# A change to a kernel

A Trainium2 kernel in raw Bass. Each change is traced through the code before it is run; then its result is given, and at the end why.

## The inputs

From the reference program:

~~~python
kernel_name = 'mk_decoder_preln_d1_seqx_r2_9cd521'
~~~

The reference program's inputs, by name, type and shape:

~~~text
x: float32 [2, 2048, 512]
ctx_1024: float32 [2, 77, 512]
mask_BxS2_ik0: int32 [2, 77]
L0_attn_Wq: float32 [1024, 512]
L0_attn_Wk: float32 [1024, 512]
L0_attn_Wv: float32 [1024, 512]
L0_attn_Wo: float32 [512, 1024]
L0_attn_rel_bias: float32 [32, 16]
L0_xattn_Wq: float32 [512, 512]
L0_xattn_bq: float32 [512]
L0_xattn_Wk: float32 [512, 512]
L0_xattn_bk: float32 [512]
L0_xattn_Wv: float32 [512, 512]
L0_xattn_bv: float32 [512]
L0_xattn_Wo: float32 [512, 512]
L0_xattn_bo: float32 [512]
L0_ffn_routing_token: float32 [512]
L0_ffn_gamma_light: float32 [512]
L0_ffn_w1_light: float32 [512, 256]
L0_ffn_b1_light: float32 [256]
L0_ffn_w2_light: float32 [256, 512]
L0_ffn_b2_light: float32 [512]
L0_ffn_gamma_heavy: float32 [512]
L0_ffn_w1_heavy: float32 [512, 2048]
L0_ffn_b1_heavy: float32 [2048]
L0_ffn_w2_heavy: float32 [2048, 512]
L0_ffn_b2_heavy: float32 [512]
~~~

## The kernel

This version passes the check below. Parts that the changes do not touch are left out, as marked.

~~~python
from contextlib import ExitStack
import concourse.bass as bass
from concourse import mybir
F32 = mybir.dt.float32
F32R = mybir.dt.float32r
I32 = mybir.dt.int32
U32 = mybir.dt.uint32
ALU = mybir.AluOpType
ACT = mybir.ActivationFunctionType
AX = mybir.AxisListType
P = 128
NB, S, D = 2, 2048, 512
H, DK = 16, 64
INNER = H * DK
KT = D // P
# ... lines 16 to 25 left out
RT = 512
# ... lines 27 to 36 left out
def segments(step):
    qb, kt = divmod(step, NT)
    near = near_columns(step)
    if near is None:
# ... lines 41 to 63 left out
def attention(nc, io, scr):
    with ExitStack() as c:
        def sb(name, shape, dt=F32):
            return c.enter_context(nc.sbuf_tensor(name, shape, dt))
# ... lines 68 to 101 left out
        x_in = c_q[:, 0:2 * D].rearrange("p (a d) -> p a d", d=D)
        xn = c_q[:, 2 * D:4 * D].rearrange("p (a d) -> p a d", d=D)
# ... lines 104 to 109 left out
        ps = c.enter_context(nc.psum_tensor("ps", [P, 8, 512], F32))
# ... lines 111 to 116 left out
        names = """const_ready consts_in bias_max bias_table bias_mm bias_stored wv_in wv_hi wv_lo stat
# ... lines 118 to 121 left out
            ctx_raw ctx near_tab held ctx_stored zeros lead""".split()
# ... lines 123 to 154 left out
        def _(pool):
# ... lines 156 to 171 left out
            def context(n, qb):
                pool.wait_ge(s["recip_in"], 64 * n + 32 * qb + 32)
                pool.wait_ge(s["ctx_raw"], 2 * n + qb + 1)
                pool.tensor_tensor(ctx_out[:], ctx_out[:], sums[:], ALU.mult).then_inc(s["ctx"], 1)
            def head(n, k, side):
                carry, own, nxt, prep = parts(n)
                if prep:
                    pool.wait_ge(s["w_hi"], n + 3)
                    pool.tensor_tensor(w_lo[:], w_in[:], w_hi[:].bitcast(F32), ALU.subtract).then_inc(s["w_split"], 1)
                if not own:
                    return
                for st in range(STEPS):
# ... lines 184 to 192 left out
                    if kt == 1:
                        past(pool, s["sum_out"], 2 * n + qb - 1)
                        pool.tensor_tensor(acc[:, qb, :], probs[:, (st - 1) % PT_RING, :], pr, ALU.add).then_inc(s["summed"], 2)
                    else:
                        pool.wait_ge(s["summed"], n * STEPS + st)
                        pool.tensor_tensor(acc[:, qb, :], acc[:, qb, :], pr, ALU.add).then_inc(s["summed"], 1)
# ... lines 199 to 201 left out
        def _(sp):
# ... lines 203 to 207 left out
            for n in s["xn_stored"] + s["vstored"]:
                sp.sem_inc(n, 1)
# ... lines 210 to 214 left out
            def norms(b, batch):
                for t in range(NT):
                    if b or t >= 2:
                        sp.wait_ge(s["xn"], b * NT + t - 1)
                    sp.dma_start(x_in[:, t % 2, :], x_rows[batch * NT + t]).then_inc(s["x_in"][t % 2], 16)
# ... lines 220 to 233 left out
            for q in range(BLOCKS):
                sp.sem_inc(s["xn_ready"][q], 32)
            def guard(m, side, half):
                sp.wait_ge(s["neg_ready"], 2 * m + half + 1)
                sp.sem_inc(s["held"], 1)
# ... lines 239 to 258 left out
            def divisors(n, qb):
# ... lines 260 to 264 left out
                sp.sem_inc(s["held"], 1)
# ... lines 266 to 276 left out
            def xn_block(tb, reload):
# ... lines 278 to 282 left out
                else:
                    sp.sem_inc(s["xn_ready"][tb], 32)
            def head(n, side, h_next=None, h_weights=None, reload=False):
# ... lines 286 to 292 left out
                if h_weights is not None:
# ... lines 294 to 301 left out
                if h_weights is not None:
# ... lines 303 to 305 left out
                if h_weights is not None:
# ... lines 307 to 310 left out
                if h_weights is not None:
# ... lines 312 to 334 left out
        def _(pe):
# ... lines 336 to 339 left out
            with pe.Fori(0, NB) as b:
# ... lines 341 to 348 left out
                def values(t):
# ... lines 350 to 353 left out
                    for half in range(2):
# ... lines 355 to 357 left out
                        for at, (k, i, j) in enumerate(TERMS):
                            mm = pe.matmul(ps[:, 2 + v % 4, :], xs[i][:, k, t * P:(t + 1) * P],
                                           (wv_hi, wv_lo)[j][:, k, half * 512:(half + 1) * 512],
                                           start=at == 0, stop=at == len(TERMS) - 1)
# ... lines 362 to 480 left out
        def _(act):
            act.wait_ge(s["bias_mm"], 1)
            act.wait_ge(s["bias_max"], 1)
            act.activation(rtab, ps[0:H, MX, :], ACT.Identity, bias=rconst[:, 2:3]).then_inc(s["bias_table"], 1)
            act.wait_ge(s["wv_in"], 16)
            act.copy(wv_hi, wv_in).then_inc(s["wv_hi"], 1)
            with act.Fori(0, NB) as b:
                def hi(t):
# ... lines 489 to 492 left out
                    act.copy(xn_hi[:, :, t * P:(t + 1) * P], ps[:, t % 2, :].rearrange("p (k n) -> p k n", k=KT)).then_inc(s["xhi"], 1)
                def vout(t):
                    g = b * NT + t
                    act.wait_ge(s["vstored"][t % 2], b * (8 * NT) + 16 * (t // 2) + 1)
                    for half in range(2):
                        act.wait_ge(s["vps"], 2 * g + half + 1)
                        act.copy(v_out[:, t % 2, half * 512:(half + 1) * 512], ps[:, 2 + (2 * t + half) % 4, :]).then_inc(s["vout"], 1)
# ... lines 500 to 503 left out
                for t in range(NT + 1):
                    if t < NT:
                        hi(t)
# ... lines 507 to 509 left out
            def split_w(m):
                act.wait_ge(s["w_in"], 16 * (m + 1))
                past(act, s["proj"], 4 * m)
                act.copy(w_hi[:], w_in[:]).then_inc(s["w_hi"], 1)
            def take_out(m, tb):
# ... lines 515 to 519 left out
                act.copy(c_q[0:64, cols].bitcast(F32R), ps[0:64, proj_bank(m, tb), :]).then_inc(s["q_hi"], 1)
            def keys_out(m, tb):
                bank = proj_bank(m, tb)
                act.copy(c_d[64:128, LOOKBACK + tb * 512:LOOKBACK + (tb + 1) * 512], ps[64:128, bank, :]).then_inc(s["k_own"], 1)
                act.copy(c_k[0:64, tb * 512:(tb + 1) * 512].bitcast(F32R), ps[64:128, bank, :]).then_inc(s["k_hi"], 1)
            def step_hi(m, tb):
                act.wait_ge(s["step"], 4 * m + tb + 1)
                act.copy(c_d[0:64, LOOKBACK + tb * 512:LOOKBACK + (tb + 1) * 512].bitcast(F32R), ps[0:64, proj_bank(m, tb), :]).then_inc(s["step_hi"], 1)
            def sums_out(n, qb):
                act.wait_ge(s["summ"], 2 * n + qb + 1)
                past(act, s["ctx"], 2 * n + qb)
                act.copy(sums[:, 0:QUARTER], ps[:, PB, 0:QUARTER]).then_inc(s["sum_out"], 1)
            def values_out(n, qb):
                act.wait_ge(s["pved"], n * STEPS + NT * (qb + 1))
                past(act, s["ctx_stored"], 32 * (2 * n + qb))
                act.copy(ctx_out[:], ps[:, PV, :]).then_inc(s["ctx_raw"], 1)
            def exp(n, k, side, st):
# ... lines 537 to 544 left out
                for a, z, which in segments(st):
                    if which == "near":
                        ins = act.activation(probs[:, st % PT_RING, a:z], near_s[:, st % 2, 0:z - a], ACT.Exp)
                    else:
                        bias = {"before": far_bias[:, side, 1:2], "after": far_bias[:, side, 0:1]}[which]
                        ins = act.activation(probs[:, st % PT_RING, a:z], sc[:, a:z], ACT.Exp, bias=bias)
# ... lines 551 to 593 left out
        def _(dve):
# ... lines 595 to 598 left out
            dve.tensor_scalar(rconst[:, 0:2], rb_t[:, FAR_AFTER:BUCKETS:BUCKETS // 2], rconst[:, 2:3], None, ALU.add).then_inc(s["bias_table"], 1)
            dve.wait_ge(s["wv_hi"], 1)
            dve.tensor_tensor(wv_lo, wv_in, wv_hi.bitcast(F32), ALU.subtract).then_inc(s["wv_lo"], 1)
            with dve.Fori(0, NB) as b:
                def stat(t):
# ... lines 604 to 607 left out
                    dve.sem_inc(s["held"], 1)
                    dve.bn_aggr(moments[:, t % 2, :], stats[:, t % 2, :]).then_inc(s["moment"], 1)
                    dve.wait_ge(s["moment"], g + 1)
                    dve.tensor_scalar(rstd[:, t % 2, 0:1], moments[:, t % 2, 1:2], EPS, None, ALU.add).then_inc(s["rstd1"], 1)
                def norm(t):
# ... lines 613 to 616 left out
                    dve.tensor_scalar(xn[:, t % 2, :], x_in[:, t % 2, :], moments[:, t % 2, 0:1], rstd[:, t % 2, 1:2],
                                      ALU.subtract, ALU.mult).then_inc(s["xn"], 1)
                def lo(t):
                    g = b * NT + t
                    dve.wait_ge(s["xhi"], g + 1)
                    dve.tensor_tensor(xn_lo[:, :, t * P:(t + 1) * P], ps[:, t % 2, :].rearrange("p (k n) -> p k n", k=KT),
                                      xn_hi[:, :, t * P:(t + 1) * P].bitcast(F32), ALU.subtract).then_inc(s["xlo"], 1)
# ... lines 624 to 626 left out
                for t in range(NT):
# ... lines 628 to 631 left out
                    lo(t)
# ... lines 633 to 635 left out
            def largest(n, side, g, pair):
                late, qt = max_tile(g)
                m = n + 1 if late else n
                at = NT * 2 * m + 2 * qt + pair
                dve.wait_ge(s["maxed"], at + 1)
# ... lines 641 to 647 left out
            def near(n, k, side, st):
# ... lines 649 to 655 left out
                dve.tensor_tensor(near_s[:, st % 2, 0:z - a], sc, near_bias[:, side, j0:j0 + z - a], ALU.add).then_inc(s["biased"], 1)
            def queries_low(m, tb):
                cols = slice(tb * 512, (tb + 1) * 512)
                dve.wait_ge(s["q_hi"], 4 * m + tb + 1)
                dve.tensor_tensor(c_q[64:128, cols].bitcast(F32R), ps[0:64, proj_bank(m, tb), :], c_q[0:64, cols], ALU.subtract).then_inc(s["q_lo"], 1)
            def step(m, tb):
# ... lines 662 to 664 left out
                dve.tensor_tensor(ps[0:64, bank, :], ps[64:128, bank, :], c_d[64:128, tb * 512:(tb + 1) * 512], ALU.subtract).then_inc(s["step"], 1)
            def step_lo(m, tb):
                cols = slice(tb * 512, (tb + 1) * 512)
                dve.wait_ge(s["step_hi"], 4 * m + tb + 1)
                dve.tensor_tensor(c_k[64:128, cols].bitcast(F32R), ps[0:64, proj_bank(m, tb), :], c_d[0:64, LOOKBACK + tb * 512:LOOKBACK + (tb + 1) * 512],
                                  ALU.subtract).then_inc(s["step_lo"], 1)
# ... lines 671 to 710 left out
                    if g == LAST_MAX and own:
                        guards(n, 1)
                    if g in RECIP_GROUPS:
                        qb = RECIP_GROUPS[g]
                        if own if qb == 0 else carry:
                            reciprocals(n if qb == 0 else n - 1, qb)
            heads(dve, head)
            reciprocals(NH - 1, 1)
    return all_of(s)
def all_of(s):
    return [x for v in s.values() for x in (v if isinstance(v, tuple) else (v,))]
TB = 4
NTILES = NB * NT
NBLK = NTILES // TB
CD, CL, CH, CK = 512, 77, 16, 32
CM = CD // P
HPT = P // CK
LIGHT = 256
LM = LIGHT // P
MASKED = -1e20
AGES = 4
def middle(nc, io, scr):
    with ExitStack() as c:
        def sb(name, shape, dt=F32):
            return c.enter_context(nc.sbuf_tensor("m_" + name, shape, dt))
        def sem(name):
            return nc.alloc_semaphore("m_" + name)
        wo = sb("wo", [P, INNER // P, D])
        wo_hi, wo_lo = (sb(n, [P, INNER // P, D], F32R) for n in ("wo_hi", "wo_lo"))
        ctx_hi, ctx_lo = (sb(n, [P, 2, INNER // P, P], F32R) for n in ("ctx_hi", "ctx_lo"))
        wq2, wk2, wv2, wo2 = (sb(n, [P, KT, CD]) for n in ("wq2", "wk2", "wv2", "wo2"))
        bq, bk = sb("bq", [P, CM]), sb("bk", [P, CM])
        bo, b2, route = (sb(n, [P, D]) for n in ("bo", "b2", "route"))
        bv = sb("bv", [CL, CD])
        enc = sb("enc", [P, NB, KT, CL])
        mask_i = sb("mask_i", [P, NB, CL], I32)
        keep, drop = sb("keep", [P, NB, CL]), sb("drop", [P, NB, CL])
        k2 = sb("k2", [P, NB, CM, HPT * CL])
# ... lines 749 to 770 stand in the diff
        ident = sb("ident", [P, P])
        ps = c.enter_context(nc.psum_tensor("m_ps", [P, 8, 512], F32))
# ... lines 773 to 779 stand in the diff
        block = c.enter_context(nc.Block())
        rows_in = io["x"].rearrange("b (t p) d -> (b t) p d", p=P)
        scr_ctx = scr["ctx"].rearrange("b h e s -> b (h e) s").rearrange("b (k p) (t s) -> b t p k s", p=P, s=P)
        scr_r3 = scr["r3"].rearrange("(j p) d -> j p d", p=P)
        scr_xb = scr["xb"].rearrange("(j p) d -> j p d", p=P)
        scr_t3 = scr["t3"].rearrange("a p k (j n) -> a j p k n", n=P)
        LOADS_KV = [(wk2, "wk2"), (wv2, "wv2"), (bk, "bk")]
        LOADS_1 = [(wo, "wo"), (wq2, "wq2"), (bq, "bq")]
        LOADS_2 = [(wo2, "wo2")]
        ROWS_1 = [(bo, "bo")]
        ROWS_2 = [(b2, "b2l"), (route, "route")]
        N_KV = 16 * (len(LOADS_KV) + 3)
        N_1 = 16 * (len(LOADS_1) + len(ROWS_1))
        N_2 = 16 * (len(LOADS_2) + len(ROWS_2))
        def known(count):
            return not isinstance(count, int) or count > 0
        def iterations(engine, iteration):
            for j in range(2 * TB):
                iteration(j, j % TB, lambda age, j=j: age <= j, True)
            with engine.Fori(2, NBLK - 1) as i:
                for a in range(TB):
                    iteration(i * TB + a, a, lambda age: True, True)
            for j in range(NTILES - TB, NTILES + AGES - 1):
                iteration(j, j % TB, lambda age, j=j: j - age < NTILES, j + 1 < NTILES)
        def loaded(j, a):
            return (j - a) * 8 + 16 * (a // 2 + 1)
        def stored_before(tile, a):
            return (tile - a % 2) * 8
        @block.sync
        def _(sp):
            for dst, name in LOADS_KV:
                sp.dma_start(dst[:], io[name]).then_inc(s["weights_kv"], 16)
            sp.dma_start(enc[:], io["enc"].rearrange("b p k c -> p b k c")).then_inc(s["weights_kv"], 16)
            sp.dma_start(mask_i[:], io["mask"].partition_broadcast(P)).then_inc(s["weights_kv"], 16)
            sp.dma_start(bv[:], io["bv"].partition_broadcast(CL)).then_inc(s["weights_kv"], 16)
            for t in range(2):
                sp.dma_start(ctx[:, t, :, :], scr_ctx[0, t]).then_inc(s["ctx_in"][t], 16)
                sp.dma_start(x[:, t, :], rows_in[t]).then_inc(s["x_in"][t], 16)
# ... lines 818 to 825 left out
            def iteration(j, a, here, more):
                side, other = a % 2, 1 - a % 2
                if here(0) and (not isinstance(j, int) or j + 2 < NTILES):
                    sp.wait_ge(s["ctx_lo"], j + 1)
                    sp.dma_start(ctx[:, side, :, :], scr_ctx[(j + 2) // NT, (j + 2) % NT]).then_inc(s["ctx_in"][side], 16)
                if here(3):
                    sp.wait_ge(s["r3"], j - 2)
                    sp.dma_start(scr_r3[j - 3], r3[:, other, :]).then_inc(s["r3_stored"][other], 16)
                    if a == 2:
                        sp.dma_start(scr["s"][(j - 6) // TB], sdot[:]).then_inc(s["s_stored"], 16)
                    sp.wait_ge(s["xb2"], j - 2)
                if more and (not isinstance(j, int) or j > 0):
                    sp.dma_start(x[:, (a + 1) % 4, :], rows_in[j + 1]).then_inc(s["x_in"][other], 16)
                if here(3):
                    sp.wait_ge(s["t3_lo"], j - 2)
                    sp.dma_start(scr_t3[0, j - 3], t3_hi[:, other, :, :].bitcast(F32)).then_inc(s["t3_stored"][other], 16)
                    sp.dma_start(scr_t3[1, j - 3], t3_lo[:, other, :, :].bitcast(F32)).then_inc(s["t3_stored"][other], 16)
                if here(2):
                    sp.wait_ge(s["xb2"], j - 1)
# ... lines 845 to 852 left out
        def _(pool):
            pool.memset(expo[:], -0.5)
            pool.memset(k2[:], 0.0).then_inc(s["zero"], 1)
# ... lines 856 to 860 left out
            for b in range(NB):
                pool.wait_ge(s["k2"], b + 1)
                for m in range(CM):
                    keys = k2[:, b, m, :].rearrange("p (h c) -> p h c", c=CL)
                    ins = pool.tensor_tensor(keys, keys, keep[:, b, :].unsqueeze(1).to_broadcast([P, HPT, CL]), ALU.mult)
                ins.then_inc(s["k2_kept"], 1)
# ... lines 867 to 869 left out
            def context_lo(j, a):
                pool.wait_ge(s["ctx_hi"], j + 1)
                pool.tensor_tensor(ctx_lo[:, a % 2, :, :], ctx[:, a % 2, :, :], ctx_hi[:, a % 2, :, :].bitcast(F32), ALU.subtract).then_inc(s["ctx_lo"], 1)
            def iteration(j, a, here, more):
                if here(3):
                    pool.wait_ge(s["sq1"], j - 2)
                    pool.tensor_tensor(sq[:, 1:2], sq[:, 1:2], expo[:], ALU.pow).then_inc(s["sq2"], 1)
                if more:
                    context_lo(j + 1, a + 1)
                if a == 2 and here(2):
                    pool.wait_ge(s["v2"], NB)
                    if known(j - 2):
                        pool.wait_ge(s["o2mm"], j - 2)
                        pool.sem_inc(s["held_pool"], 1)
                    pool.tensor_copy(v2_now[:], v2[:, (j - 2) // NT, :]).then_inc(s["v2_now"], 1)
                if here(0):
                    pool.wait_ge(s["ep1"], j + 1)
                    pool.tensor_tensor(rs[:, 0:1], rs[:, 0:1], expo[:], ALU.pow).then_inc(s["pw1"], 1)
                    pool.wait_ge(s["pw1"], j + 1)
                    if known(j):
                        pool.wait_ge(s["xn1"], j)
                    pool.sem_inc(s["held_pool"], 1)
                    pool.tensor_scalar(shift[:, 0:1], rs[:, 0:1], mom[:, 0, 0:1], -1.0, ALU.mult, ALU.mult).then_inc(s["sh1"], 1)
                    if known(j - 3):
                        pool.wait_ge(s["xb_stored"][a % 2], (j - a % 2) * 8 - 16)
                    pool.tensor_tensor(xb[:, a, :], x[:, a, :], bo[:], ALU.add).then_inc(s["xb1"], 1)
                if here(2):
                    pool.wait_ge(s["ep2"], j - 1)
                    pool.tensor_tensor(rs[:, 1:2], rs[:, 1:2], expo[:], ALU.pow).then_inc(s["pw2"], 1)
                    pool.wait_ge(s["pw2"], j - 1)
                    if known(j - 2):
                        pool.wait_ge(s["xn3"], j - 2)
                    pool.sem_inc(s["held_pool"], 1)
                    pool.tensor_scalar(shift[:, 1:2], rs[:, 1:2], mom[:, 1, 0:1], -1.0, ALU.mult, ALU.mult).then_inc(s["sh2"], 1)
                    pool.tensor_tensor(xb[:, (a + 2) % 4, :], x[:, (a + 2) % 4, :], b2[:], ALU.add).then_inc(s["xb2"], 1)
            context_lo(0, 0)
            iterations(pool, iteration)
        @block.tensor
        def _(pe):
            pe.wait_ge(s["weights_kv"], N_KV)
            pe.wait_ge(s["const"], 1)
            for b in range(NB):
                if b:
                    pe.wait_ge(s["k2"], b)
                for m in range(CM):
                    for k in range(KT):
                        mm = pe.matmul(ps[:, m, 0:CL], wk2[:, k, m * P:(m + 1) * P], enc[:, b, k, :], start=k == 0, stop=k == KT - 1)
                mm.then_inc(s["k2mm"], 1)
                if b:
                    pe.wait_ge(s["v2"], b)
                for k in range(KT):
# ... lines 921 to 927 stand in the diff
                    pe.wait_ge(s["p"], j - 1)
                for m in (2 * pair, 2 * pair + 1):
                    if m == 0 and known(j - 3):
                        pe.wait_ge(s["t3_lo"], j - 3)
                    if m == 1 and known(j - 2):
                        pe.wait_ge(s["x2"], j - 2)
                    if m >= 2:
                        pe.wait_ge(s["pt"], (j - 2) * CM + m - 1)
                    for hh in range(HPT):
                        mm = pe.transpose(ps[0:CL, TP + m % 2, hh * P:(hh + 1) * P], e[:, a % 2, m * HPT + hh, :], ident[:])
# ... lines 938 to 944 stand in the diff
                for m in (2 * pair, 2 * pair + 1):
# ... lines 946 to 952 stand in the diff
                if here(0):
                    pe.wait_ge(s["ctx_lo"], j + 1)
                    if not here(1):
                        pe.wait_ge(s["wo_lo"], 1)
                    if known(j):
                        pe.wait_ge(s["x1"], j)
                    terms = [(k, part, w) for k in range(INNER // P) for part, w in ((ctx_hi, wo_hi), (ctx_hi, wo_lo), (ctx_lo, wo_hi))]
                    for at, (k, part, w) in enumerate(terms):
                        mm = pe.matmul(ps[:, WO, :], part[:, a % 2, k, :], w[:, k, :], start=at == 0, stop=at == len(terms) - 1)
                    mm.then_inc(s["wo"], 1)
                for pair in range(CM // 2):
                    if here(2):
                        probs_turned(j, a, pair)
                    if here(1):
                        energies(j, a, pair)
                if here(2):
                    pe.wait_ge(s["pt"], (j - 1) * CM)
                    pe.wait_ge(s["v2_now"], (j - 2 - (a - 2) % 4) // 4 + 1)
                    if known(j - 2):
                        pe.wait_ge(s["o2_lo"], j - 2)
                    for m in range(CM):
                        for hh in range(HPT):
                            h = m * HPT + hh
                            mm = pe.matmul(ps[CK * hh:CK * hh + CK, PV, m * P:(m + 1) * P], v2_now[:, h * CK:(h + 1) * CK], pt[:, h, :],
                                           start=True, stop=True)
                    mm.then_inc(s["o2mm"], 1)
                if here(3):
                    pe.wait_ge(s["r3"], j - 2)
                    if known(j - 3):
                        pe.wait_ge(s["t3_lo"], j - 3)
                    for k in range(KT):
                        mm = pe.transpose(ps[:, ROWS, k * P:(k + 1) * P], r3[:, 1 - a % 2, k * P:(k + 1) * P], ident[:])
                    mm.then_inc(s["rt"], 1)
# ... lines 986 to 992 stand in the diff
                if here(2):
                    pe.wait_ge(s["o2_hi"], j - 1)
                    if not here(3):
                        pe.wait_ge(s["wo2_lo"], 1)
                    terms = [(k, part, w) for part, w in ((o2_hi, wo2_hi), (o2_hi, wo2_lo), (o2_lo, wo2_hi)) for k in range(CM)]
                    for at, (k, part, w) in enumerate(terms):
                        if at == 2 * CM:
                            pe.wait_ge(s["o2_lo"], j - 1)
                        mm = pe.matmul(ps[:, WO2, :], part[:, k, :], w[:, k, :], start=at == 0, stop=at == len(terms) - 1)
                    mm.then_inc(s["w2mm"], 1)
                if here(0):
                    pe.wait_ge(s["turned1"], j + 1)
                    for m in range(CM):
                        for k in range(KT):
                            mm = pe.matmul(ps[:, Q2, m * P:(m + 1) * P], wq2[:, k, m * P:(m + 1) * P], turned1[:, k, :], start=k == 0, stop=k == KT - 1)
                    mm.then_inc(s["q2mm"], 1)
            iterations(pe, iteration)
        @block.scalar
        def _(act):
            act.wait_ge(s["weights_kv"], N_KV)
            act.wait_ge(s["zero"], 1)
            for b in range(NB):
                act.wait_ge(s["k2mm"], b + 1)
                for m in range(CM):
                    for hh in range(HPT):
                        r = slice(CK * hh, CK * hh + CK)
                        ins = act.activation(k2[r, b, m, hh * CL:(hh + 1) * CL], ps[r, m, 0:CL], ACT.Identity, bias=bk[r, m:m + 1])
# ... lines 1020 to 1025 stand in the diff
                for m in (2 * pair, 2 * pair + 1):
                    act.wait_ge(s["tp"], (j - 2) * CM + m + 1)
                    if m == 0 and known(j - 2):
                        act.wait_ge(s["o2mm"], j - 2)
                    act.copy(pt[:, HPT * m:HPT * (m + 1), :], ps[0:CL, TP + m % 2, :].rearrange("p (k n) -> p k n", n=P)).then_inc(s["pt"], 1)
            def context_hi(j, a):
                act.wait_ge(s["ctx_in"][a % 2], (j - a) * 8 + 16 * (a // 2 + 1))
                if known(j - 1):
                    act.wait_ge(s["wo"], j - 1)
                act.copy(ctx_hi[:, a % 2, :, :], ctx[:, a % 2, :, :]).then_inc(s["ctx_hi"], 1)
            def iteration(j, a, here, more):
                if here(3):
                    act.wait_ge(s["sh2"], j - 2)
                    if known(j - 4):
                        act.wait_ge(s["r3"], j - 4)
                    act.activation(xn3[:, 1 - a % 2, :], x[:, (a + 1) % 4, :], ACT.Identity, bias=shift[:, 1:2], scale=rs[:, 1:2]).then_inc(s["xn3"], 1)
                    act.wait_ge(s["xn3"], j - 2)
# ... lines 1043 to 1049 stand in the diff
                    probs_out(j, 0)
                    probs_out(j, 1)
                if here(0):
# ... lines 1053 to 1059 stand in the diff
                        act.wait_ge(s["w2mm"], j - 2)
                    act.copy(o2_hi[:], ps[:, PV, :].rearrange("p (m n) -> p m n", n=P)).then_inc(s["o2_hi"], 1)
                if here(3):
                    act.wait_ge(s["rt"], j - 2)
                    if known(j - 4):
                        act.wait_ge(s["t3_stored"][1 - a % 2], 2 * stored_before(j - 3, a + 1))
                    act.copy(t3_hi[:, 1 - a % 2, :, :], ps[:, ROWS, :].rearrange("p (k n) -> p k n", n=P)).then_inc(s["t3_hi"], 1)
                if here(0):
# ... lines 1068 to 1074 stand in the diff
                    act.activation(et, et, ACT.Exp, scale=CK ** -0.5).then_inc(s["ex"], 1)
                if here(0):
                    act.wait_ge(s["q2mm"], j + 1)
# ... lines 1078 to 1084 stand in the diff
        def _(dve):
            dve.wait_ge(s["weights_kv"], N_KV)
            dve.tensor_scalar(keep[:], mask_i[:], 0.0, None, ALU.not_equal).then_inc(s["mask1"], 1)
            dve.wait_ge(s["mask1"], 1)
            dve.tensor_scalar(drop[:], keep[:], -MASKED, MASKED, ALU.mult, ALU.add).then_inc(s["mask1"], 1)
            for b in range(NB):
                dve.wait_ge(s["v2mm"], b + 1)
# ... lines 1092 to 1097 stand in the diff
                st, mo, ep = (("st1", "mo1", "ep1"), ("st2", "mo2", "ep2"))[side]
                dve.bn_stats(stats[:, side, :], x[:, ring, :]).then_inc(s[st], 1)
                dve.wait_ge(s[st], count)
                if known(count - 1):
                    dve.wait_ge(s[("xn1", "xn3")[side]], count - 1)
                dve.sem_inc(s["held"], 1)
                dve.bn_aggr(mom[:, side, :], stats[:, side, :]).then_inc(s[mo], 1)
                dve.wait_ge(s[mo], count)
                dve.tensor_scalar(rs[:, side:side + 1], mom[:, side, 1:2], EPS, None, ALU.add).then_inc(s[ep], 1)
            def iteration(j, a, here, more):
                et = e[:, 1 - a % 2, :, :]
                out, ring_3 = 1 - a % 2, (a + 1) % 4
                if here(3):
                    dve.wait_ge(s["xn3"], j - 2)
                    if known(j - 3):
# ... lines 1113 to 1122 stand in the diff
                    dve.tensor_tensor(x[:, a, :], ps[:, WO, :], x[:, a, :], ALU.add).then_inc(s["x1"], 1)
                    dve.wait_ge(s["x1"], j + 1)
                    moments(a, 0, j + 1)
                if here(3):
                    dve.wait_ge(s["sq2"], j - 2)
                    if known(j - 4):
                        dve.wait_ge(s["r3_stored"][out], stored_before(j - 3, a + 1))
                    dve.tensor_scalar(r3[:, out, :], xn3[:, out, :], sq[:, 1:2], float(D) ** 0.5, ALU.mult, ALU.mult).then_inc(s["r3"], 1)
                if here(1):
                    dve.wait_ge(s["emm"], j)
                    if known(j - 2):
                        dve.wait_ge(s["tp"], (j - 2) * CM)
                    masked = drop[:, (j - 1) // NT, :].unsqueeze(1).to_broadcast([P, CH, CL])
                    dve.tensor_tensor(et, scores_ps.rearrange("p (h c) -> p h c", c=CL), masked, ALU.add).then_inc(s["e1"], 1)
                    dve.wait_ge(s["e1"], j)
                if here(2):
                    dve.wait_ge(s["o2_hi"], j - 1)
                    if known(j - 2):
                        dve.wait_ge(s["w2mm"], j - 2)
                    dve.tensor_tensor(o2_lo[:], ps[:, PV, :].rearrange("p (m n) -> p m n", n=P), o2_hi[:].bitcast(F32), ALU.subtract).then_inc(s["o2_lo"], 1)
                if here(1):
                    dve.tensor_reduce(mx[:], et, AX.X, ALU.max).then_inc(s["mx"], 1)
                    dve.wait_ge(s["mx"], j)
                    dve.tensor_tensor(et, et, mx[:].unsqueeze(2).to_broadcast([P, CH, CL]), ALU.subtract).then_inc(s["e2"], 1)
                if here(3):
                    dve.wait_ge(s["t3_hi"], j - 2)
                    dve.tensor_tensor(t3_lo[:, out, :, :], ps[:, ROWS, :].rearrange("p (k n) -> p k n", n=P),
                                      t3_hi[:, out, :, :].bitcast(F32), ALU.subtract).then_inc(s["t3_lo"], 1)
                if here(2):
                    ring = (a + 2) % 4
                    dve.wait_ge(s["w2mm"], j - 1)
                    dve.wait_ge(s["xb1"], j - 1)
                    dve.tensor_tensor(x[:, ring, :], ps[:, WO2, :], xb[:, ring, :], ALU.add).then_inc(s["x2"], 1)
                    dve.wait_ge(s["x2"], j - 1)
                    moments(ring, 1, j - 1)
                if here(1):
                    dve.wait_ge(s["ex"], j)
                    dve.tensor_reduce(sm[:], et, AX.X, ALU.add).then_inc(s["sm"], 1)
                    dve.wait_ge(s["sm"], j)
                    dve.reciprocal(sm[:], sm[:]).then_inc(s["rc"], 1)
                    dve.wait_ge(s["rc"], j)
                    dve.tensor_tensor(et, et, sm[:].unsqueeze(2).to_broadcast([P, CH, CL]), ALU.mult).then_inc(s["p"], 1)
# ... lines 1165 to 1168 left out
HT = NUM_HEAVY // P
N_ITERS, K_ROUTE, ROUTE_EPS = 50, 8.0, 0.1
LOWEST_EXP = -87.33654
LEVEL_BITS, LEVELS = 6, 5
# ... lines 1173 to 1175 left out
HIDDEN = [(ch, m, at) for ch in range(NCHUNK) for m in range(LM) for at in range(len(HIDDEN_TERMS))]
# ... lines 1177 to 1183 left out
def hidden_done(i):
    last = len(HIDDEN_TERMS) - 1
    return [ch * LM + m for ch, m, at in hidden_of(i) if at == last]
# ... lines 1187 to 1192 left out
def routed(nc, io, scr, out, index):
    with ExitStack() as c:
        def sb(name, shape, dt=F32):
            return c.enter_context(nc.sbuf_tensor("r_" + name, shape, dt))
# ... lines 1197 to 1199 left out
        w2 = sb("w2", [P, HM, D])
        hidden = w2[:, :, :].rearrange("p (m a) d -> p m (a d)", m=LM)
        gamma, b1 = sb("gamma", [P, KT]), sb("b1", [P, HM])
        b2 = sb("b2", [P, D])
# ... lines 1204 to 1210 left out
        dif, ex = sb("dif", [P, NB, NT]), sb("ex", [P, NB, NT])
# ... lines 1212 to 1227 left out
        r3 = sb("r3", [P, NB, HT, D])
        y = sb("y", [P, NB, HT, D])
# ... lines 1230 to 1235 left out
        wl2 = sb("wl2", [P, LM, D])
# ... lines 1237 to 1239 left out
        ps = c.enter_context(nc.psum_tensor("r_ps", [P, 8, 512], F32))
        s = {n: sem(n) for n in """weights const zero s_in m1 m2 m3 gam low dif ex mm total logs neg_a arg kept sc1 sc score w
# ... lines 1242 to 1289 left out
        def _(pool):
# ... lines 1291 to 1299 left out
            for k in range(KT):
                ins = pool.tensor_scalar(wl1[:, k, :], wl1[:, k, :], gamma_l[:, k:k + 1], None, ALU.mult)
# ... lines 1302 to 1305 left out
            pool.tensor_tensor(wl1_lo[:], wl1, wl1_hi[:].bitcast(F32), ALU.subtract).then_inc(s["wl1_lo"], 1)
            for b in range(NB):
                pool.wait_ge(s["index"], b + 1)
                for t in range(HT):
                    pool.indirect_dma_start(r3[:, b, t, :], None, scr["r3"], bass.IndirectOffsetOnAxis(index[b][t][:, 0:1], 0)).then_inc(s["gathered"][b], 16)
# ... lines 1311 to 1321 left out
        def _(pe):
            pe.wait_ge(s["const"], 1)
            def hidden_mm(ch, m, at):
                q = ch * LM + m
                if at == 0:
# ... lines 1327 to 1332 left out
                k, part, w = HIDDEN_TERMS[at]
                mm = pe.matmul(ps[:, 1 + q % 3, :], (wl1_hi, wl1_lo)[w][:, k, m * P:(m + 1) * P], t3[:, ch % 2, part, k, :],
                               start=at == 0, stop=at == len(HIDDEN_TERMS) - 1)
                if at == len(HIDDEN_TERMS) - 1:
# ... lines 1337 to 1344 left out
            for i in range(N_ITERS):
                pe.wait_ge(s["ex"], i + 1)
                pe.matmul(ps[:, 0, 0:NB * NT], ones[:], ex[:].rearrange("p b t -> p (b t)"), start=True, stop=True).then_inc(s["mm"], 1)
                for ch, m, at in hidden_of(i):
                    hidden_mm(ch, m, at)
# ... lines 1350 to 1387 left out
            for b in range(NB):
                for t in range(HT):
# ... lines 1390 to 1397 left out
                    for k in range(KT):
                        mm = pe.transpose(ps[:, t % 2, k * P:(k + 1) * P], r3[:, b, t, k * P:(k + 1) * P], ident[:])
# ... lines 1400 to 1415 left out
        def _(act):
            act.preload_act_table_set("natural_log_exp_and_others")
            for i in range(N_ITERS):
                act.wait_ge(s["dif"], i + 1)
                act.activation(ex[:], dif[:], ACT.Exp, scale=1.0 / ROUTE_EPS).then_inc(s["ex"], 1)
                act.wait_ge(s["total"], i + 1)
                act.activation(logs[:], total[:], ACT.Ln, scale=1.0 / K_ROUTE).then_inc(s["logs"], 1)
                if i == GELU_AFTER:
                    act.wait_ge(s["light_in"], N_LIGHT)
                    for q in range(NCHUNK * LM):
                        part = hidden[:, q % LM, q // LM * TOKENS:(q // LM + 1) * TOKENS]
                        act.wait_ge(s["hidden"], q + 1)
                        act.activation(part, part, ACT.Gelu, bias=bl1[:, q % LM:q % LM + 1]).then_inc(s["gelu_l"], 1)
            act.wait_ge(s["arg"], 1)
            act.activation(ex[:], dif[:], ACT.Exp, scale=1.0 / ROUTE_EPS).then_inc(s["sc1"], 1)
            act.wait_ge(s["bc"], 1)
            act.copy(rows[:], ps[:, 4:8, :].rearrange("p a n -> p (a n)")).then_inc(s["bcr"], 1)
            act.wait_ge(s["weights"], N_LOADS)
            for b in range(NB):
                for t in range(HT):
                    act.wait_ge(s["tr"], HT * b + t + 1)
                    act.copy(turned[:, :, t * P:(t + 1) * P], ps[:, t % 2, :].rearrange("p (k n) -> p k n", k=KT)).then_inc(s["trt"], 1)
# ... lines 1438 to 1440 left out
                for m in range(HM):
                    act.wait_ge(s["gmm"], HM * b + m + 1)
                    act.activation(gelu[:, m, :], ps[:, 2 + m % 4, :], ACT.Gelu, bias=b1[:, m:m + 1]).then_inc(s["g"], 1)
        @block.vector
        def _(dve):
# ... lines 1446 to 1458 left out
            def light_out(j):
# ... lines 1460 to 1463 left out
                dve.tensor_tensor(light[:, j % 4, :], ps[:, 4 + j % 4, :], xb[:, j % 4, :], ALU.add).then_inc(s["light"], 1)
            for i in range(N_ITERS):
                dve.tensor_tensor(low[:], s_max[:], neg_a[:].unsqueeze(2).to_broadcast([P, NB, NT + 1]), ALU.min).then_inc(s["low"], 1)
                dve.wait_ge(s["low"], i + 1)
                dve.tensor_tensor(dif[:], low[:, :, 0:NT], spread(low[:, :, NT]), ALU.subtract).then_inc(s["dif"], 1)
# ... lines 1469 to 1473 left out
                dve.tensor_reduce(total[:], ps[:, 0, 0:NB * NT].rearrange("p (b t) -> p b t", b=NB), AX.X, ALU.add).then_inc(s["total"], 1)
                dve.wait_ge(s["logs"], i + 1)
                dve.scalar_tensor_tensor(neg_a[:], logs[:], ROUTE_EPS, low[:, :, NT], ALU.mult, ALU.add).then_inc(s["neg_a"], 1)
                dve.wait_ge(s["neg_a"], i + 1)
            dve.tensor_tensor(low[:, :, 0:NT], s_max[:, :, 0:NT], spread(neg_a[:]), ALU.subtract).then_inc(s["kept"], 1)
# ... lines 1479 to 1484 left out
            dve.tensor_tensor(score[:], ex[:], kept[:], ALU.mult).then_inc(s["score"], 1)
# ... lines 1486 to 1488 left out
            dve.tensor_scalar(weight[:], score[:], -1.0, 1.0, ALU.mult, ALU.add).then_inc(s["w"], 1)
            dve.wait_ge(s["w"], 1)
            dve.wait_ge(s["weights"], N_LOADS)
            dve.tensor_tensor(what[:, :, :, 1], score[:], weight[:], ALU.add)
            for b in range(NB):
                dve.tensor_scalar(what[:, b, :, 0], tokens[:], float(b * S), None, ALU.add)
            for lv in range(LEVELS):
                shift = LEVEL_BITS * (LEVELS - 1 - lv)
# ... lines 1497 to 1500 left out
                dve.tensor_scalar(hits[:], rows[:], level[:].bitcast(F32), 0.0, ALU.is_ge, ALU.add,
                                  accum_out=count[:]).then_inc(s["cnt"], 1)
# ... lines 1503 to 1507 left out
                dve.tensor_scalar(found[:], ps[:, 0, 0:1], 1.0, -1.0, ALU.mult, ALU.add).then_inc(s["f1"], 1)
                dve.wait_ge(s["f1"], lv + 1)
                dve.tensor_scalar(level[:], found[:], shift, None, ALU.logical_shift_left).then_inc(s["f2"], 1)
# ... lines 1511 to 1526 left out
            dve.tensor_reduce(need[:], tot(1), AX.X, ALU.add).then_inc(s["r1"], 1)
            for b in range(NB):
                ins = dve.tensor_tensor_scan(run[:, b, :], ps[:, 2, b * NT:(b + 1) * NT], zeros[:, b, :], 0.0, ALU.add, ALU.add)
            ins.then_inc(s["r1"], 1)
            dve.wait_ge(s["r1"], 2)
            dve.tensor_tensor(place[:], run[:], tot(2), ALU.subtract).then_inc(s["r2"], 1)
            dve.wait_ge(s["r2"], 1)
            dve.tensor_tensor(run[:], place[:], tot(3), ALU.add).then_inc(s["r2"], 1)
            dve.wait_ge(s["r2"], 2)
            dve.tensor_tensor(place[:], run[:], spread(need[:]), ALU.add).then_inc(s["r3s"], 1)
# ... lines 1537 to 1539 left out
            dve.tensor_tensor(place[:], run[:], tie[:], ALU.mult).then_inc(s["r3s"], 1)
            dve.wait_ge(s["r3s"], 3)
            dve.tensor_tensor(pick[:], place[:], over[:], ALU.add).then_inc(s["sel"], 1)
            dve.wait_ge(s["sel"], 1)
            dve.wait_ge(s["mm2"], 1)
            for b in range(NB):
                ins = dve.tensor_tensor_scan(run[:, b, :], ps[:, 4, b * NT:(b + 1) * NT], zeros[:, b, :], 1.0, ALU.add, ALU.add)
            ins.then_inc(s["p1"], 1)
            dve.wait_ge(s["p1"], 1)
            dve.tensor_tensor(place[:], run[:], tot(4), ALU.subtract).then_inc(s["p1"], 1)
            dve.wait_ge(s["p1"], 2)
            dve.tensor_tensor(run[:], place[:], tot(5), ALU.add).then_inc(s["p1"], 1)
            dve.wait_ge(s["p1"], 3)
            dve.tensor_tensor(place[:], run[:], pick[:], ALU.mult).then_inc(s["p2"], 1)
            dve.wait_ge(s["p2"], 1)
            dve.tensor_scalar(run[:], place[:], -1.0, None, ALU.add).then_inc(s["place"], 1)
# ... lines 1556 to 1570 left out
            for k in range(KT):
                ins = dve.tensor_scalar(w1[:, k, :], w1[:, k, :], gamma[:, k:k + 1], None, ALU.mult)
            ins.then_inc(s["gam"], 1)
            for b in range(NB):
                dve.wait_ge(s["y_in"][b], 16 * HT)
                for t in range(HT):
                    g = HT * b + t + 1
                    dve.wait_ge(s["ymm"], g)
                    dve.tensor_tensor(r3[:, b, t, :], ps[:, (6 + t) % 8, :], b2[:], ALU.add).then_inc(s["y1"], 1)
                    dve.wait_ge(s["y1"], g)
                    dve.scalar_tensor_tensor(y[:, b, t, :], r3[:, b, t, :], picked[:, b, t, 1:2], y[:, b, t, :], ALU.mult, ALU.add).then_inc(s["y"], 1)
# ... lines 1582 to 1584 left out
def program(nc, io, out):
    scr = {}
    index = [[nc.alloc_sbuf_tensor(f"index{b}{t}", [P, 1], I32) for t in range(HT)] for b in range(NB)]
    rt = nc.dram_tensor("scr_rtab", (H, RT), F32, kind="Internal")
    scr["rtab_h"] = rt
    scr["rtab"] = rt.ap()
    scr["rconst"] = nc.dram_tensor("scr_rconst", (H, 4), F32, kind="Internal").ap()
    scr["near"] = nc.dram_tensor("scr_near", (H, P, NEAR), F32, kind="Internal").ap()
    scr["v"] = nc.dram_tensor("scr_v", (NB, H, P, NT, DK), F32, kind="Internal").ap()
    scr["xn"] = nc.dram_tensor("scr_xn", (2, P, KT, S), F32, kind="Internal").ap()
    scr["ctx"] = nc.dram_tensor("scr_ctx", (NB, H, DK, S), F32, kind="Internal").ap()
    scr["inv"] = nc.dram_tensor("scr_inv", (QBLK, QW), F32, kind="Internal").ap()
    scr["neg"] = nc.dram_tensor("scr_neg", (QBLK, QW), F32, kind="Internal").ap()
    clear(nc, attention(nc, io, scr))
    scr["t3"] = nc.dram_tensor("scr_t3", (2, P, KT, NB * S), F32, kind="Internal").ap()
    scr["xb"] = nc.dram_tensor("scr_xb", (NB * S, D), F32, kind="Internal").ap()
    scr["r3"] = nc.dram_tensor("scr_r3", (NB * S, D), F32, kind="Internal").ap()
    scr["s"] = nc.dram_tensor("scr_s", (NBLK, P, TB), F32, kind="Internal").ap()
    clear(nc, middle(nc, io, scr))
    routed(nc, io, scr, out, index)
def kernel(**inputs):
# ... lines 1606 to 1613 left out
    arrays = {
# ... lines 1615 to 1620 left out
        "wo": tiles(a["L0_attn_Wo"].T),
        "wq2": tiles(a["L0_xattn_Wq"].T), "wk2": tiles(a["L0_xattn_Wk"].T),
        "wv2": tiles(a["L0_xattn_Wv"].T), "wo2": tiles(a["L0_xattn_Wo"].T),
        "bq": columns(a["L0_xattn_bq"]), "bk": columns(a["L0_xattn_bk"]),
        "bv": a["L0_xattn_bv"], "bo": a["L0_xattn_bo"],
        "enc": a["ctx_1024"].transpose(0, 2, 1).reshape(NB, KT, P, CL).transpose(0, 2, 1, 3),
        "mask": a["mask_BxS2_ik0"],
        "route": a["L0_ffn_routing_token"],
# ... lines 1629 to 1645 left out
    out = nc.dram_tensor("out_0", (NB, S, D), F32, kind="ExternalOutput").ap()
# ... lines 1647 to 1663 left out
~~~

## The check

Each version is built for the chip and then run in the instruction-level simulator with its race detector on. The run must end, and the outputs must be finite and agree with the reference within bounds. A version can fail by a data race, a semaphore race, a deadlock, NaN or inf, wrong values, a read of memory that it has not written, or a refusal by the build. The simulator fills memory that was never written with NaN and refuses most reads of bytes that still belong to an earlier tile.

## Change 1, to the kernel above

~~~diff
--- before.py
+++ after.py
@@ -749,22 +749,22 @@
         v2 = sb("v2", [CL, NB, CD])
         v2_now = sb("v2_now", [CL, CD])
         ctx = sb("ctx", [P, 2, INNER // P, P])
+        k2_hi, k2_lo = (sb(n, [P, NB, CM, HPT * CL], F32R) for n in ("k2_hi", "k2_lo"))
         x = sb("x", [P, 4, D])
         xb = wo[:, 0:4, :]
-        xn1, xn3 = sb("xn1", [P, D]), sb("xn3", [P, 2, D])
-        r3 = sb("r3", [P, 2, D])
-        turned1 = sb("turned1", [P, KT, P])
+        xn1, turned1 = wo[:, 4, :], wo[:, 5, :].rearrange("p (k n) -> p k n", n=P)
+        junk, junk_v = wo[:, 6, :], wo[:, 7, :]
+        xn3, r3 = wk2[:, 0:2, :], wk2[:, 2:4, :]
+        pt = wv2[0:CL, :, :].rearrange("p a (h n) -> p (a h) n", n=P)
         t3_hi, t3_lo = (sb(n, [P, 2, KT, P], F32R) for n in ("t3_hi", "t3_lo"))
-        q2 = sb("q2", [P, CM, P])
+        q2_hi, q2_lo = (sb(n, [P, CM, P], F32R) for n in ("q2_hi", "q2_lo"))
         e = sb("e", [P, 2, CH, CL])
-        pt = sb("pt", [CL, CH, P])
         o2_hi, o2_lo = (sb(n, [P, CM, P], F32R) for n in ("o2_hi", "o2_lo"))
         wo2_hi, wo2_lo = (sb(n, [P, KT, CD], F32R) for n in ("wo2_hi", "wo2_lo"))
         stats = sb("stats", [P, 2, 6])
         mom = sb("mom", [P, 2, 2])
         rs, shift = sb("rs", [P, 2]), sb("shift", [P, 2])
         sq = sb("sq", [P, 2])
-        junk, junk_v = sb("junk", [P, D]), sb("junk_v", [P, D])
         sdot = sb("sdot", [P, TB])
         mx, sm = sb("mx", [P, CH]), sb("sm", [P, CH])
         expo = sb("expo", [P, 1])
@@ -773,7 +773,7 @@
         scores_ps = ps[:, 0:3, :].rearrange("p a n -> p (a n)")[:, 0:CH * CL]
         TP, WO, PV, TURN, WO2, Q2, ROWS = 3, 5, 6, 7, 4, 7, 3
         s = {n: sem(n) for n in """const weights_kv weights_1 weights_2 k2mm k2 k2_kept v2mm v2 v2_now wo x1 xb1 st1 mo1 ep1 pw1 xn1 tr1
-            turned1 q2mm q2 emm e1 mx e2 ex sm rc p tp pt o2mm o2_hi o2_lo w2mm x2 xb2 sh1 sh2 wo2_hi wo2_lo st2 mo2 ep2 pw2 xn3 ss sq1 sq2 dot r3 rt t3_hi t3_lo
+            turned1 q2mm q2 emm e1 mx e2 ex sm rc p tp pt o2mm o2_hi o2_lo w2mm x2 xb2 sh1 sh2 k2_hi k2_lo q2_lo wo2_hi wo2_lo st2 mo2 ep2 pw2 xn3 ss sq1 sq2 dot r3 rt t3_hi t3_lo
             wo_hi wo_lo ctx_hi ctx_lo mask1 zero held held_pool s_stored""".split()}
         for n in ("ctx_in", "x_in", "xb_stored", "r3_stored", "t3_stored"):
             s[n] = (sem(n + "0"), sem(n + "1"))
@@ -921,7 +921,7 @@
                     mm = pe.matmul(ps[0:CL, 4, :], enc[:, b, k, :], wv2[:, k, :], start=k == 0, stop=k == KT - 1)
                 mm.then_inc(s["v2mm"], 1)
             pe.wait_ge(s["weights_1"], N_1)
-            pe.wait_ge(s["k2_kept"], NB)
+            pe.wait_ge(s["k2_lo"], 1)
             pe.wait_ge(s["v2"], NB)
             def probs_turned(j, a, pair):
                 if pair == 0:
@@ -938,7 +938,7 @@
                     mm.then_inc(s["tp"], 1)
             def energies(j, a, pair):
                 if pair == 0:
-                    pe.wait_ge(s["q2"], j * CM)
+                    pe.wait_ge(s["q2_lo"], j * CM)
                     if known(j - 1):
                         pe.wait_ge(s["e1"], j - 1)
                 batch = (j - 1) // NT
@@ -946,7 +946,9 @@
                     at, end = m * HPT * CL, (m + 1) * HPT * CL
                     cuts = [at] + [n for n in (512, 1024) if at < n < end] + [end]
                     for lo, hi in zip(cuts, cuts[1:]):
-                        mm = pe.matmul(scores_ps[:, lo:hi], q2[:, m, :], k2[:, batch, m, lo - at:hi - at], start=True, stop=True)
+                        for q, k in ((q2_hi, k2_hi), (q2_hi, k2_lo), (q2_lo, k2_hi)):
+                            mm = pe.matmul(scores_ps[:, lo:hi], q[:, m, :], k[:, batch, m, lo - at:hi - at],
+                                           start=k is k2_hi and q is q2_hi, stop=q is q2_lo)
                 if pair == CM // 2 - 1:
                     mm.then_inc(s["emm"], 1)
             def iteration(j, a, here, more):
@@ -986,7 +988,7 @@
                 if here(0):
                     pe.wait_ge(s["xn1"], j + 1)
                     if known(j):
-                        pe.wait_ge(s["q2"], j * CM)
+                        pe.wait_ge(s["q2_lo"], j * CM)
                     for k in range(KT):
                         mm = pe.transpose(ps[:, TURN, k * P:(k + 1) * P], xn1[:, k * P:(k + 1) * P], ident[:])
                     mm.then_inc(s["tr1"], 1)
@@ -1020,6 +1022,8 @@
                 ins.then_inc(s["k2"], 1)
             act.wait_ge(s["weights_1"], N_1)
             act.copy(wo_hi[:], wo[:]).then_inc(s["wo_hi"], 1)
+            act.wait_ge(s["k2_kept"], NB)
+            act.copy(k2_hi[:], k2[:]).then_inc(s["k2_hi"], 1)
             act.wait_ge(s["weights_2"], N_2)
             act.copy(wo2_hi[:], wo2[:]).then_inc(s["wo2_hi"], 1)
             def probs_out(j, pair):
@@ -1043,7 +1047,7 @@
                     if known(j - 3):
                         act.wait_ge(s["ss"], j - 3)
                         act.wait_ge(s["sq1"], j - 3)
-                    act.activation(junk[:], xn3[:, 1 - a % 2, :], ACT.Square, accum_out=sq[:, 0:1]).then_inc(s["ss"], 1)
+                    act.activation(junk, xn3[:, 1 - a % 2, :], ACT.Square, accum_out=sq[:, 0:1]).then_inc(s["ss"], 1)
                 if more:
                     context_hi(j + 1, a + 1)
                 if here(2):
@@ -1053,7 +1057,7 @@
                     act.wait_ge(s["sh1"], j + 1)
                     if known(j):
                         act.wait_ge(s["tr1"], j)
-                    act.activation(xn1[:], x[:, a, :], ACT.Identity, bias=shift[:, 0:1], scale=rs[:, 0:1]).then_inc(s["xn1"], 1)
+                    act.activation(xn1, x[:, a, :], ACT.Identity, bias=shift[:, 0:1], scale=rs[:, 0:1]).then_inc(s["xn1"], 1)
                 if here(2):
                     act.wait_ge(s["o2mm"], j - 1)
                     if known(j - 2):
@@ -1068,7 +1072,7 @@
                     act.wait_ge(s["tr1"], j + 1)
                     if known(j):
                         act.wait_ge(s["q2mm"], j)
-                    act.copy(turned1[:], ps[:, TURN, :].rearrange("p (k n) -> p k n", n=P)).then_inc(s["turned1"], 1)
+                    act.copy(turned1, ps[:, TURN, :].rearrange("p (k n) -> p k n", n=P)).then_inc(s["turned1"], 1)
                 if here(1):
                     act.wait_ge(s["e2"], j)
                     et = e[:, 1 - a % 2, :, :]
@@ -1078,7 +1082,7 @@
                     if known(j):
                         act.wait_ge(s["emm"], j)
                     for m in range(CM):
-                        act.activation(q2[:, m, :], ps[:, Q2, m * P:(m + 1) * P], ACT.Identity, bias=bq[:, m:m + 1]).then_inc(s["q2"], 1)
+                        act.activation(q2_hi[:, m, :], ps[:, Q2, m * P:(m + 1) * P], ACT.Identity, bias=bq[:, m:m + 1]).then_inc(s["q2"], 1)
             context_hi(0, 0)
             iterations(act, iteration)
         @block.vector
@@ -1092,6 +1096,8 @@
                 dve.tensor_tensor(v2[:, b, :], ps[0:CL, 4, :], bv[:], ALU.add).then_inc(s["v2"], 1)
             dve.wait_ge(s["wo_hi"], 1)
             dve.tensor_tensor(wo_lo[:], wo[:], wo_hi[:].bitcast(F32), ALU.subtract).then_inc(s["wo_lo"], 1)
+            dve.wait_ge(s["k2_hi"], 1)
+            dve.tensor_tensor(k2_lo[:], k2[:], k2_hi[:].bitcast(F32), ALU.subtract).then_inc(s["k2_lo"], 1)
             dve.wait_ge(s["wo2_hi"], 1)
             dve.tensor_tensor(wo2_lo[:], wo2[:], wo2_hi[:].bitcast(F32), ALU.subtract).then_inc(s["wo2_lo"], 1)
             def moments(ring, side, count):
@@ -1113,10 +1119,18 @@
                         dve.wait_ge(s["dot"], j - 3)
                         if ring_3 == 0:
                             dve.wait_ge(s["s_stored"], (j - 3) * (16 // TB))
-                    dve.tensor_tensor_reduce(junk_v[:], xn3[:, out, :], route[:], 1.0, 0.0, ALU.mult, ALU.add,
+                    dve.tensor_tensor_reduce(junk_v, xn3[:, out, :], route[:], 1.0, 0.0, ALU.mult, ALU.add,
                                              sdot[:, ring_3:ring_3 + 1]).then_inc(s["dot"], 1)
                     dve.wait_ge(s["ss"], j - 2)
                     dve.tensor_scalar(sq[:, 1:2], sq[:, 0:1], 1e-24, None, ALU.max).then_inc(s["sq1"], 1)
+                if here(1):
+                    if known(j - 1):
+                        dve.wait_ge(s["emm"], j - 1)
+                    dve.wait_ge(s["q2"], j * CM)
+                    dve.sem_inc(s["held"], 1)
+                    for m in range(CM):
+                        dve.scalar_tensor_tensor(q2_lo[:, m, :], ps[:, Q2, m * P:(m + 1) * P], bq[:, m:m + 1], q2_hi[:, m, :].bitcast(F32),
+                                                 ALU.add, ALU.subtract).then_inc(s["q2_lo"], 1)
                 if here(0):
                     dve.wait_ge(s["wo"], j + 1)
                     dve.wait_ge(s["x_in"][a % 2], loaded(j, a))
~~~

### Trace

1. Hunks in order.
 - Buffers: adds `k2_hi, k2_lo` and `q2_hi, q2_lo` (F32R). It drops the separate `xn1`, `xn3`, `r3`, `turned1`, `q2`, `pt`, `junk`, `junk_v`. Six of those names become views of `wo` slots 4 to 7 and of `wk2`; `pt` becomes a view of `wv2`.
 - Semaphores: adds `k2_hi`, `k2_lo`, `q2_lo`.
 - PE prologue: the `k2_kept` wait becomes `k2_lo >= 1`.
 - `energies`: waits on `q2_lo`; three matmuls per cut into banks 0 to 2.
 - PE turn: the bank 7 guard becomes `q2_lo`.
 - ACT prologue: `k2_hi` copy after `k2_kept >= NB`.
 - ACT: `junk`, `xn1`, `turned1` lose `[:]`; `q2_hi` replaces `q2`.
 - DVE prologue: `k2_lo` subtraction.
 - DVE iteration: `junk_v` loses `[:]`; a new `here(1)` block writes `q2_lo` from bank 7.

2. Space per partition. Removed: xn1 2048, xn3 4096, r3 4096, turned1 2048, q2 2048, pt 8192, two junks 4096, which is 26624 bytes. Added: each k2 half is 2*4*308*4 = 9856, so 19712, plus 4096 for the q2 halves, 23808 in all. The total shrinks by 2816 bytes.

3. View shapes. `wo` is [P, 8, 512], so slots 4 to 7 exist and do not touch `xb = wo[:, 0:4, :]`. `wk2[:, 0:2, :]` and `[:, 2:4, :]` are disjoint [P, 2, 512] views. `wv2[0:CL]` is [77, 4, 512], rearranged to [77, 16, 128]: CH is 16. Outer step 512 equals four steps of 128, so the merge is regular. `turned1` is [P, 4, 128]. All shapes match the old ones.

4. Can `xn1` be written while DVE still reads `wo` for `wo_lo`? ACT waits `sh1`, Pool issues it after `ep1`, and DVE's `ep1` follows `x1`, which waits `wo >= j+1`. PE's first such matmul has `pe.wait_ge(s["wo_lo"], 1)`. The chain begins with completion of `wo_lo`, and `wo_lo` waits `wo_hi`. `turned1` comes after `tr1`, later still. `junk` and `junk_v` follow `xn3` of a tile that passed through the same chain. Later matmuls read `wo_hi` and `wo_lo`, not `wo`.

5. Do `xn3` and `r3` overwrite live `wk2`? Its printed reader is the `k2mm` loop, and ACT itself waits `k2mm, b + 1` for both batches before iterating. `xn3` is ACT's write. `r3` is a DVE write after `sq2`, which follows `sq1`, `ss` and `xn3`. Both are ordered.

6. Does `pt` overwrite live `wv2`? ACT's copy waits `tp`. PE issues those transposes after `pe.wait_ge(s["v2"], NB)`, and `v2` comes from DVE after `v2mm`. The readers finished first. The old `pt` guard `o2mm` still covers reuse.

7. Startup waits: is there a cycle? ACT: k2 activations, `weights_1`, `wo_hi`, `k2_kept >= 2`, `k2_hi`, `weights_2`. Pool's multiplications need `k2`, and `keep`, which DVE computes first. DVE: mask, v2 for both batches, `wo_lo`, `k2_lo` after `k2_hi`, `wo2_lo`. PE's k2/v2 work needs earlier `k2` and `v2`, then it waits `k2_lo`. No edge printed points back. Pool lines 856 to 860 are left out, but the passing code already reached `k2_kept >= 2` through them.

8. Who writes `k2_hi` and `k2_lo` before PE reads them? ACT writes all 2464 elements, including the blocks zeroed by Pool's memset; DVE waits `k2_hi` and writes all of `k2_lo`. PE's `k2_lo >= 1` covers both. It also implies ACT has read the k2 products out of banks 0 to 2 before scores are written.

9. Accumulation in `energies`. Cuts are 0-308; 308-512, 512-616; 616-924; 924-1024, 1024-1232. None crosses a bank. Term one has both hi, so `start` is true; term two has `k` equal to `k2_lo`; term three has `q` equal to `q2_lo`, so only it stops. Does a later start in the same bank damage an earlier cut? The Trainium skill's PSUM page says `first_mm` clears bits, not data, over the bank and quadrants. Each cut finishes its three terms before the next cut starts, so no open group is lost. Transposes interleaved between pairs go to banks 3 and 4. The names `q` and `k` are local and harm nothing.

10. Operands. The `q2_lo` instruction takes `ps` from PSUM as its one PSUM tensor input, `bq` as a [P, 1] scalar and `q2_hi` from SBUF, all starting at partition 0; the output is SBUF. The PSUM page allows VectorE one PSUM tensor input. (ps + bq) - q2_hi is the right remainder, and hi*hi + hi*lo + lo*hi keeps the product close to fp32. `bq` belongs to `weights_1`, waited by ACT before `wo_hi`, which DVE waits on.

11. Counts for `q2_lo`. At j=0 only `here(0)` holds: ACT brings `q2` to 4. At j=1 DVE skips the `emm` wait, waits `q2 >= 4`, and makes `q2_lo` 4; PE's energies wait 4. At j=9 DVE waits `emm >= 8`, meaning tile 7's energies are done, and `q2 >= 36`; then `q2_lo` becomes 36 and PE waits 36. At j=NTILES=32, `here(1)` holds and the count ends at 128, which PE waits for. At j=33 neither side runs.

12. Bank 7 and `q2_hi` reuse. Is ACT reading the bank while DVE does? DVE waits for all four `q2` increments. ACT's next read of bank 7 follows `tr1`, and PE's transposes wait `q2_lo >= j*CM`, so DVE is done. At j=0 `known(0)` skips the wait, with nothing earlier to protect. ACT's next `q2_hi` write waits `q2mm >= j+1`, which lies behind those transposes, and `emm >= j`. Both readers are covered.

13. Steady-state deadlock? DVE at iteration j needs `q2` of tile j-1 before `x1`. That comes from the end of ACT iteration j-1, after `q2mm` at the end of PE iteration j-1. PE j-1 needs `xn1` (through DVE's `ep1` of j-1), `o2_lo`, `r3` and `t3_lo` of iteration j-1 or earlier, and `q2_lo` of j-1. None needs DVE iteration j. The block before it, needing `xn3` and `ss` of ACT iteration j, also stands after ACT j-1 in order. PE j may run its `wo` matmuls, then waits on `q2_lo`, which DVE reaches without any PE j work. No cycle.

14. Neighbouring instructions on DVE: the preceding writes are `sq`, `sdot` and `junk_v`; the four `q2_lo` writes are disjoint and read nothing they produce. The added `held` increment has no printed waiter. Three added semaphores bring this stage to under a hundred.

15. Weighing: no fault was found. The riskiest new access is DVE's second reading of bank 7 while PE wants to turn the next tile there; `pe.wait_ge(s["q2_lo"], j * CM)` ahead of the transposes closes it. Next is the reuse of `wo`, closed by `wo_lo` through `wo`, `x1` and `ep1`. The forecast is a pass, with residual risk in the left-out lines.

Verdict before the run: it passes the check (chance of passing: 88 in 100).

### Result

The version passed the check. It also gave the right result on a Trainium2 chip.

## Why change 1 passed

A near version failed with a data race:

~~~text
PsumBankConflict: PSUM bank conflict (core 0): DVE READ(m_ps) and the earlier Activation READ(m_ps) both use PSUM bank 7, partitions 0-31, and nothing orders them: the earlier instruction is Activation instruction #2701 and engine DVE is only synchronized with Activation instructions through #2698.
Prior Instruction I-12079 : ACT Activation out=[dt.float32r@m_q2_hi_set+384:[[512, 128], [1, 128]]] in=[dt.float32@m_ps_set+3968:[[4096, 128], [1, 128]], dt.float32@m_bq_set+3:[[4, 128], [1, 1]], 1, 0] func=ActivationFunctionType.Identity  update:S[m_q2]++1
[cut]
~~~

From that version to this one:

~~~diff
--- before.py
+++ after.py
@@ -1127,6 +1127,7 @@
                     if known(j - 1):
                         dve.wait_ge(s["emm"], j - 1)
+                    dve.wait_ge(s["q2"], j * CM)
+                    dve.sem_inc(s["held"], 1)
                     for m in range(CM):
-                        dve.wait_ge(s["q2"], (j - 1) * CM + m + 1)
                         dve.scalar_tensor_tensor(q2_lo[:, m, :], ps[:, Q2, m * P:(m + 1) * P], bq[:, m:m + 1], q2_hi[:, m, :].bitcast(F32),
                                                  ALU.add, ALU.subtract).then_inc(s["q2_lo"], 1)
~~~

The easiest place to break is bank 7 (`Q2`, shared with `TURN`). ACT reads it in four activations writing `q2_hi`, and the new DVE block reads it again for `q2_lo`. The PSUM page counts two engines on one bank and quadrant as a collision, reads against reads included, whichever columns they touch.

The line that keeps it right is `dve.wait_ge(s["q2"], j * CM)` ahead of the loop: all four activations of tile j-1 have completed before DVE's first read.

The near version waited per piece, `dve.wait_ge(s["q2"], (j - 1) * CM + m + 1)`. That orders only the data of piece m, so DVE's first read could run beside ACT's later pieces. The message shows this: ACT's activation at `m_ps_set+3968`, which is bank 7, column 384, m = 3, is #2701, while DVE is synchronized only through #2698, three activations earlier, m = 0. So the DVE reader is likely its m = 0 instruction.

On the other side, PE's `pe.wait_ge(s["q2_lo"], j * CM)` keeps the next transposes out of bank 7 until DVE is done. The rule comes from the skill page and the message.

The trace in hindsight. The forecast was right. Step 12 decided it: "DVE waits for all four `q2` increments", with step 11's counts (4 at j=1, 36 at j=9, 128 at j=32), which recount correctly. It asked the bank question the near version fails. Step 13's "PE j-1 needs" list omits other waits, such as `p`, `x2` and `pt`, but asserts no wrong order for those it gives.
Step 14: "Three added semaphores bring this stage to under a hundred"; the printed names, `const` through `s_stored`, come to 67, plus ten in pairs, 77, so the claim holds. That `held` has "no printed waiter" is true of the printed code; whether anything waits on it in the left-out lines is not shown.
Step 7 rested on left-out Pool lines; the pass settles that doubt and the build's space.

To carry over. When a second engine is added as a reader of a PSUM bank and quadrant that another engine reads in pieces, check that its wait covers the last piece in that bank and quadrant, not just the piece whose data it needs.
